# A change to a kernel

A Trainium2 kernel in raw Bass. Each change is traced through the code before it is run; then its result is given, and at the end why.

## The inputs

From the reference program:

~~~python
kernel_name = 'mk_xattn_ffn_d2_seqx_r4_07a3d7'
~~~

The reference program's inputs, by name, type and shape:

~~~text
x: float32 [4, 1024, 256]
ctx_1024: float32 [4, 154, 256]
mask_BxSxS2_ik1: int32 [4, 1024, 154]
mask_Bx1xSxS2_ff0: float32 [4, 1, 1024, 154]
L0_xattn_w_q: float32 [256, 256]
L0_xattn_b_q: float32 [256]
L0_xattn_w_k: float32 [256, 256]
L0_xattn_b_k: float32 [256]
L0_xattn_w_v: float32 [256, 256]
L0_xattn_b_v: float32 [256]
L0_xattn_w_o: float32 [256, 256]
L0_xattn_b_o: float32 [256]
L0_ffn_Wg: float32 [8, 256]
L0_ffn_W1: float32 [8, 512, 256]
L0_ffn_W2: float32 [8, 512, 256]
L0_ffn_W3: float32 [8, 256, 512]
L1_xattn_wo_w: float32 [256, 256]
L1_xattn_wo_b: float32 [256]
L1_ffn_w_gate: float32 [704, 256]
L1_ffn_w_up: float32 [704, 256]
L1_ffn_w_down: float32 [256, 704]
~~~

## The kernel

This version passes the check below. Parts that the changes do not touch are left out, as marked.

~~~python
from contextlib import ExitStack, contextmanager
import numpy as np
import concourse.bass as bass
from concourse import mybir
F32, F32R, BF16, I32, U32 = (mybir.dt.float32, mybir.dt.float32r, mybir.dt.bfloat16, mybir.dt.int32,
                             mybir.dt.uint32)
ALU = mybir.AluOpType
ACT = mybir.ActivationFunctionType
AX = mybir.AxisListType
P = 128
LOG_P = 7
B, S, D = 4, 1024, 256
# ... lines 13 to 15 left out
NT = TOK // P
BLK = 512
NB = TOK // BLK
TPB = BLK // P
KC = D // P
# ... lines 21 to 33 left out
def layer_norm(nc, sb, sem, stats, tag):
    total, gap, spread = sb("ln_total", [P, NT]), sb("ln_gap", [P, NT]), sb("ln_spread", [P, NT])
    var, sd, inv = sb("ln_var", [P, NT]), sb("ln_sd", [P, NT]), sb("ln_inv", [P, NT])
# ... lines 37 to 39 left out
    def vector(e):
# ... lines 41 to 62 left out
        e.scalar_tensor_tensor(out=shift[:], in0=total[:], scalar=-0.5, in1=rstd[:], op0=ALU.mult,
                               op1=ALU.mult).then_inc(norm_ready, 1)
# ... lines 65 to 76 left out
    def sem(name):
        used.append(nc.alloc_semaphore(name=prefix + name))
        return used[-1]
# ... lines 80 to 82 left out
def constants(nc, ident, ident_b):
    with ExitStack() as ctx:
        sem = ctx.enter_context(stage_semaphores(nc, "id_"))
        zeroed, drawn = sem("zeroed"), sem("drawn")
        block = ctx.enter_context(nc.Block())
        @block.gpsimd
        def _(e):
            e.memset(ident[:], 0.0).then_inc(zeroed, 1)
            e.wait_ge(zeroed, 1)
            e.affine_select(out=ident[:], in_=ident[:], compare_op=ALU.not_equal, fill=1.0, base=0,
                            pattern=[[-1, P]], channel_multiplier=1).then_inc(drawn, 1)
            e.wait_ge(drawn, 1)
            e.tensor_copy(ident_b[:], ident[:]).then_inc(drawn, 1)
def prepare_keys(nc, X, stats, x, ctxT, wkT, bk, wvT, bv, key_parts, v_dram):
    with ExitStack() as ctx:
        def sb(name, shape, dt=F32):
            return ctx.enter_context(nc.sbuf_tensor("pk_" + name, shape, dt))
        sem = ctx.enter_context(stage_semaphores(nc, "pk_"))
# ... lines 101 to 113 left out
        block = ctx.enter_context(nc.Block())
        @block.sync
        def _(e):
            e.dma_start(cT[:], ctxT.rearrange("(c p) t -> p c t", p=P)).then_inc(w_loaded, 16)
            e.dma_start(wk[:], wkT.rearrange("(c p) t -> p c t", p=P)).then_inc(w_loaded, 16)
            e.dma_start(wv[:], wvT.rearrange("(c p) t -> p c t", p=P)).then_inc(w_loaded, 16)
            e.dma_start(bks[:], bk).then_inc(w_loaded, 16)
            e.dma_start(bvs[:], bv.partition_broadcast(P)).then_inc(w_loaded, 16)
            for q in range(4):
                e.dma_start(X[:, q * 8:q * 8 + 8, :], x[q * 8:q * 8 + 8].rearrange("n p d -> p n d")
                            ).then_inc(x_loaded[q], 16)
            for l, steps in ((1, 4), (0, 8)):
                e.wait_ge(cut, steps)
                for i in range(3):
                    e.dma_start(key_parts[l, i].rearrange("(c p) t -> p c t", p=P), parts[l][:, i, :, :]
                                ).then_inc(stored, 16)
            e.wait_ge(v_taken, 2 * B)
            for b in range(B):
                e.dma_start(v_dram[b, 0:KM, :], vm[:, b, :]).then_inc(stored, 16)
                e.dma_start(v_dram[b, KM:SK, :], vr[:, b, :]).then_inc(stored, 16)
            e.wait_ge(stored, 16 * (6 + 2 * B))
        @block.tensor
        def _(e):
            e.wait_ge(w_loaded, 80)
            for m in range(KC):
                for a in range(2):
                    for c in range(KC):
                        mm = e.matmul(ps[:, 2 * m + a, 0:half], wk[:, c, m * P:(m + 1) * P],
                                      cT[:, c, a * half:(a + 1) * half], start=(c == 0), stop=(c == KC - 1))
                    mm.then_inc(k_ready, 1)
            for b in range(B):
                if b >= 2:
                    e.wait_ge(v_taken, 2 * (b - 1))
                for r, (lo, n) in enumerate(((0, KM), (KM, KR))):
                    for c in range(KC):
                        mm = e.matmul(ps[0:n, 4 + 2 * (b % 2) + r, 0:D], cT[:, c, b * SK + lo:b * SK + lo + n],
                                      wv[:, c, :], start=(c == 0), stop=(c == KC - 1))
                    mm.then_inc(v_ready, 1)
        @block.vector
        def _(e):
            e.wait_ge(w_loaded, 80)
            def split(src, p, n):
                e.tensor_copy(p[:, 0], src).then_inc(cut, 1)
                e.wait_ge(cut, n + 1)
                e.tensor_tensor(rest[:], src, p[:, 0], ALU.subtract).then_inc(cut, 1)
# ... lines 159 to 161 left out
                e.tensor_tensor(p[:, 2], rest[:], p[:, 1], ALU.subtract).then_inc(cut, 1)
                e.wait_ge(cut, n + 4)
            def quarter_stats(q):
                e.wait_ge(x_loaded[q], 16)
                with e.Fori(0, NT // 16) as i:
                    for t in range(4):
                        tile_stats(e, X, stats, q * (NT // 4) + 4 * i + t).then_inc(x_stats, 1)
            split(cT[:], parts[1], 0)
            quarter_stats(0)
            for m in range(KC):
                for a in range(2):
                    e.wait_ge(k_ready, 2 * m + a + 1)
                    e.tensor_scalar(kf[:, m, a * half:(a + 1) * half], ps[:, 2 * m + a, 0:half],
                                    bks[:, m:m + 1], DK ** -0.5, ALU.add, ALU.mult).then_inc(k_taken, 1)
# ... lines 176 to 186 left out
def prepare_queries(nc, X, stats, ident, query_parts, wqT=None, bq=None):
    tag = "q0_" if wqT is not None else "q1_"
    with ExitStack() as ctx:
        def sb(name, shape, dt=F32):
            return ctx.enter_context(nc.sbuf_tensor(tag + name, shape, dt))
        sem = ctx.enter_context(stage_semaphores(nc, tag))
        project = wqT is not None
        rstd, shift, norm_ready, ln_vector, ln_scalar = layer_norm(nc, sb, sem, stats, "")
# ... lines 195 to 197 left out
        tp = ctx.enter_context(nc.psum_tensor(tag + "tp", [P, 2, KC, BLK], F32))
        qp = ctx.enter_context(nc.psum_tensor(tag + "qp", [P, 2, KC, BLK], F32))
        src = qp if project else tp
        w_loaded, zero_bias = sem("w_loaded"), sem("zero_bias")
        xn_ready, tp_ready, xnT_ready, qp_ready = (sem(s) for s in ("xn_ready", "tp_ready", "xnT_ready", "qp_ready"))
# ... lines 203 to 205 left out
        block = ctx.enter_context(nc.Block())
        @block.sync
        def _(e):
            if project:
                e.dma_start(wq[:], wqT.rearrange("(c p) t -> p c t", p=P)).then_inc(w_loaded, 16)
                e.dma_start(bqs[:], bq).then_inc(w_loaded, 16)
            with e.Fori(0, NB // 2) as i:
                for k in range(2):
                    e.wait_ge(part2, 2 * i + k + 1)
                    for c in range(3):
                        e.dma_start(query_parts[c].rearrange("(m p) t -> p m t", p=P)[
                            :, :, bass.ts(2 * i + k, BLK)], parts[:, k, c, :, :]).then_inc(stored[k], 16)
            for k in range(2):
                e.wait_ge(stored[k], 48 * (NB // 2))
        @block.scalar
        def _(e):
# ... lines 222 to 224 left out
            def normalise(i, k):
                for t in range(TPB):
                    e.activation(xn[:, k, t, :], X[:, (2 * i + k) * TPB + t, :], ACT.Identity,
                                 bias=shift[:, bass.ds((2 * i + k) * TPB + t, 1)],
                                 scale=rstd[:, bass.ds((2 * i + k) * TPB + t, 1)]).then_inc(xn_ready, 1)
            with e.Fori(0, NB // 2) as i:
                for k in range(2):
                    e.wait_ge(tp_ready, 2 * i)
# ... lines 233 to 242 left out
        def _(e):
            if project:
                e.wait_ge(w_loaded, 32)
            with e.Fori(0, NB // 2) as i:
                for k in range(2):
# ... lines 248 to 253 left out
                    mm.then_inc(tp_ready, 1)
# ... lines 255 to 264 left out
        def _(e):
# ... lines 266 to 271 left out
            with e.Fori(0, NB // 2) as i:
                if project:
                    for k in range(2):
                        e.wait_ge(tp_ready, 2 * i + k + 1)
# ... lines 276 to 288 left out
def attention(nc, tag, X, stats, ident, ident_b, query_parts, key_parts, v_dram, mask, maskT, woT, bo, exact_mask, relu):
    MDT = F32R if exact_mask else BF16
    NMP = 2 if exact_mask else 1
    with ExitStack() as ctx:
        def sb(name, shape, dt=F32):
            return ctx.enter_context(nc.sbuf_tensor(tag + name, shape, dt))
        def pb(name, shape, dt=F32):
            return ctx.enter_context(nc.psum_tensor(tag + name, shape, dt))
        sem = ctx.enter_context(stage_semaphores(nc, tag))
# ... lines 298 to 347 left out
        block = ctx.enter_context(nc.Block())
# ... lines 349 to 408 left out
        def _(e):
# ... lines 410 to 421 left out
            e.tensor_copy(identm[:], ident[:]).then_inc(spread_set, 1)
            for j in range(4):
                e.tensor_copy(spread_f[0:32, 32 * j:32 * j + KR], ident[0:32, 0:KR]).then_inc(spread_set, 1)
            e.wait_ge(spread_set, 5)
            e.tensor_copy(spread[:], spread_f[:]).then_inc(spread_set, 1)
            def convert1(n, b, k):
# ... lines 428 to 432 left out
                e.tensor_scalar(M1[:, k], raw1[:, k], 0.0, NEG, ALU.is_equal, ALU.mult).then_inc(mask1_ready, 1)
            def convert2(n, b, k):
# ... lines 435 to 438 left out
                for m, (raw, out) in enumerate(pairs):
# ... lines 440 to 444 left out
                    else:
                        e.tensor_scalar(out[:, 0], raw, 0.0, NEG, ALU.is_equal, ALU.mult).then_inc(mask2_ready, 1)
# ... lines 447 to 473 left out
        def _(e):
# ... lines 475 to 527 left out
            def out(n, k, t, step, turned):
                T = TPB * n + t
# ... lines 530 to 553 left out
            def body(b, first, last):
                for k in range(2):
# ... lines 556 to 563 left out
                    for u in range(NU2):
# ... lines 565 to 574 left out
                        t, step = out_step(u)
# ... lines 576 to 583 left out
        def _(e):
# ... lines 585 to 600 left out
            def body(b, first, last):
                for k in range(2):
                    n = 2 * b + k
                    ahead, behind = not (last and k == 1), not (first and k == 0)
                    for u in range(NU2):
# ... lines 606 to 612 left out
                        t, step = out_step(u)
# ... lines 614 to 622 left out
        def _(e):
# ... lines 624 to 636 left out
            def cut_max(n, b, k):
# ... lines 638 to 642 left out
                e.tensor_scalar(p[0], rmax[:, k], -1.0, None, ALU.mult).then_inc(nparts_step, 1)
                e.wait_ge(nparts_step, 5 * n + 1)
                e.scalar_tensor_tensor(out=r[0], in0=rmax[:, k], scalar=-1.0, in1=p[0], op0=ALU.mult,
                                       op1=ALU.subtract).then_inc(nparts_step, 1)
# ... lines 647 to 649 left out
                e.tensor_tensor(r[1], r[0], p[1], ALU.subtract).then_inc(nparts_step, 1)
                e.wait_ge(nparts_step, 5 * n + 4)
                e.tensor_copy(p[2], r[1]).then_inc(nparts_step, 1)
            def normalise(T):
# ... lines 654 to 657 left out
                e.reciprocal(rsum[:], y[:, :, DK]).then_inc(rsum_ready, 1)
# ... lines 659 to 661 left out
                e.tensor_tensor(cn[:].rearrange("p (h d) -> p h d", h=H), y[:, :, 0:DK],
                                rsum[:].unsqueeze(2).to_broadcast([P, H, DK]), ALU.mult).then_inc(cn_ready, 1)
            def residual(T):
# ... lines 665 to 667 left out
                e.tensor_tensor(o[:], Y1[:, D:2 * D], bos[:], ALU.add).then_inc(o_taken, 1)
                e.wait_ge(o_taken, T + 1)
                e.scalar_tensor_tensor(out=X[:, T, :], in0=o[:], scalar=0.0, in1=X[:, T, :],
                                       op0=ALU.max if relu else ALU.add, op1=ALU.add).then_inc(x_ready, 1)
                e.wait_ge(x_ready, T + 1)
                tile_stats(e, X, stats, T).then_inc(x_stats, 1)
# ... lines 674 to 685 left out
            def body(b, first, last):
                if not first:
                    copy_keys(b)
                for k in range(2):
                    n = 2 * b + k
                    ahead, behind = not (last and k == 1), not (first and k == 0)
                    for u in range(NU2):
# ... lines 693 to 696 left out
                                cut_max(n + 1, b + k, 1 - k)
                        t, step = out_step(u)
                        if behind and step == 0:
                            normalise(TPB * (n - 1) + t)
                        if behind and step == 2:
                            residual(TPB * (n - 1) + t)
            batches(e, body)
            for t in range(TPB):
# ... lines 705 to 716 stand in the diff
        W3 = outer.enter_context(nc.sbuf_tensor("m_W3", [P, NE, FC, D], F32))
        best = outer.enter_context(nc.sbuf_tensor("m_best", [P, NT, 8], F32))
        best_i = outer.enter_context(nc.sbuf_tensor("m_best_i", [P, NT, 8], U32))
        row_of = outer.enter_context(nc.sbuf_tensor("m_row_of", [P, MB], U32))
        gate_of = outer.enter_context(nc.sbuf_tensor("m_gate_of", [P, MB], F32))
        expert_of = outer.enter_context(nc.sbuf_tensor("m_expert_of", [P, MB], I32))
# ... lines 723 to 729 stand in the diff
            return ctx.enter_context(nc.sbuf_tensor("r_" + name, shape, dt))
        sem = ctx.enter_context(stage_semaphores(nc, "r_"))
        rstd, shift, norm_ready, ln_vector, ln_scalar = layer_norm(nc, sb, sem, stats, "")
        xn, xnT, wg = sb("xn", [P, 2, TPB, D]), sb("xnT", [P, 2, KC, BLK]), sb("wg", [P, KC, NE])
        top, top_i = sb("top", [P, 2, TPB, 8]), sb("top_i", [P, 2, TPB, 8], U32)
        zero = sb("zero", [P, D])
        tp = ctx.enter_context(nc.psum_tensor("r_tp", [P, 2, KC, BLK], F32))
# ... lines 737 to 740 left out
        xn_ready, tp_ready, xnT_ready, lg_ready, best_ready, index_ready = (
            sem(s) for s in ("xn_ready", "tp_ready", "xnT_ready", "lg_ready", "best_ready", "index_ready"))
        acc_v = acc_dram[0:TOK].rearrange("(t p) d -> p t d", p=P)
        xn_v = xn_dram[0:TOK].rearrange("(t p) d -> p t d", p=P)
        block = ctx.enter_context(nc.Block())
        @block.sync
        def _(e):
            e.dma_start(wg[:], wgT.rearrange("(c p) t -> p c t", p=P)).then_inc(wg_loaded, 16)
            e.dma_start(acc_v, X[:]).then_inc(stored, 16)
            e.wait_ge(zeroed, 1)
            e.dma_start(acc_dram[TOK:TOK + P, :], zero[:]).then_inc(stored, 16)
            e.dma_start(xn_dram[TOK:TOK + P, :], zero[:]).then_inc(stored, 16)
            with e.Fori(0, NB // 2) as i:
                for k in range(2):
                    e.wait_ge(xn_ready, TPB * (2 * i + k + 1))
                    e.dma_start(xn_v[:, bass.ts(2 * i + k, TPB), :], xn[:, k]).then_inc(xn_stored[k], 16)
                    x = 2 * i + k
                    e.dma_start(W1[:, x], w1T[x].rearrange("(c p) f -> p c f", p=P)).then_inc(w_loaded, 16)
                    e.dma_start(W2[:, x], w2T[x].rearrange("(c p) f -> p c f", p=P)).then_inc(w_loaded, 16)
                    e.dma_start(W3[:, x], w3T[x].rearrange("(c p) f -> p c f", p=P)).then_inc(w_loaded, 16)
            e.wait_ge(stored, 48)
            for k in range(2):
                e.wait_ge(xn_stored[k], 16 * (NB // 2))
            e.wait_ge(w_loaded, 48 * NE)
        @block.scalar
        def _(e):
            ln_scalar(e)
            e.wait_ge(norm_ready, 1)
            with e.Fori(0, NB // 2) as i:
                for k in range(2):
                    e.wait_ge(tp_ready, 2 * i)
                    e.wait_ge(xn_stored[k], 16 * i)
                    for t in range(TPB):
                        T = (2 * i + k) * TPB + t
                        e.activation(xn[:, k, t, :], X[:, T, :], ACT.Identity, bias=shift[:, bass.ds(T, 1)],
                                     scale=rstd[:, bass.ds(T, 1)]).then_inc(xn_ready, 1)
        @block.tensor
        def _(e):
            e.wait_ge(wg_loaded, 16)
            with e.Fori(0, NB // 2) as i:
                for k in range(2):
# ... lines 782 to 787 left out
                    mm.then_inc(tp_ready, 1)
# ... lines 789 to 798 left out
        def _(e):
            e.memset(zero[:], 0.0).then_inc(zeroed, 1)
            ln_vector(e)
            with e.Fori(0, NB // 2) as i:
                for k in range(2):
                    e.wait_ge(tp_ready, 2 * i + k + 1)
# ... lines 805 to 807 left out
                for k in range(2):
# ... lines 809 to 818 left out
                    e.tensor_copy(best[:, bass.ts(n, TPB), :], top[:, k]).then_inc(kept, 1)
                    e.tensor_copy(best_i[:, bass.ts(n, TPB), :], top_i[:, k]).then_inc(kept, 1)
            e.wait_ge(kept, 2 * NB)
def sort_pairs(nc, ident, best, best_i, row_of, gate_of, expert_of):
    with ExitStack() as ctx:
        def sb(name, shape, dt=F32):
            return ctx.enter_context(nc.sbuf_tensor("s_" + name, shape, dt))
        sem = ctx.enter_context(stage_semaphores(nc, "s_"))
        count_i, count = sb("count_i", [P, P], I32), sb("count", [P, P])
        token_i, token1 = sb("token_i", [P, NT], I32), sb("token1", [P, NT])
        empty_i, empty = sb("empty_i", [P, 1], I32), sb("empty", [P, 1])
        before, ones = sb("before", [P, P], BF16), sb("ones", [P, P], BF16)
# ... lines 831 to 851 left out
        step, hot_ready, hot_used = sem("step"), sem("hot_ready"), sem("hot_used")
        block = ctx.enter_context(nc.Block())
        @block.gpsimd
        def _(e):
            e.iota(count_i[:], pattern=[[1, P]], base=0, channel_multiplier=0).then_inc(drawn, 1)
            e.iota(token_i[:], pattern=[[P, NT]], base=1, channel_multiplier=1).then_inc(drawn, 1)
            e.iota(empty_i[:], pattern=[[0, 1]], base=TOK, channel_multiplier=1).then_inc(drawn, 1)
            e.memset(before_f[:], 0.0).then_inc(drawn, 1)
            e.memset(ones[:], 1.0).then_inc(const_ready, 1)
            e.memset(zeros[:], 0.0).then_inc(const_ready, 1)
            e.memset(ones_f[:], 1.0).then_inc(const_ready, 1)
            e.wait_ge(drawn, 4)
            e.affine_select(out=before_f[:], in_=before_f[:], compare_op=ALU.is_ge, fill=1.0, base=0,
                            pattern=[[-1, P]], channel_multiplier=1).then_inc(drawn, 1)
            e.wait_ge(drawn, 5)
            e.tensor_copy(before[:], before_f[:]).then_inc(const_ready, 1)
            e.tensor_copy(count[:], count_i[:]).then_inc(const_ready, 1)
            e.tensor_copy(token1[:], token_i[:]).then_inc(const_ready, 1)
            e.tensor_copy(empty[:], empty_i[:]).then_inc(const_ready, 1)
        @block.scalar
        def _(e):
            e.wait_ge(diff_ready, 1)
            e.activation(ediff[:], diff[:], ACT.Exp).then_inc(ediff_ready, 1)
        @block.tensor
        def _(e):
            e.wait_ge(const_ready, 7)
            e.wait_ge(both_ready, 1)
            m = both[:].rearrange("p t e -> p (t e)")
            e.matmul(ps[:, 0, 0:NT * NE], before[:], m, start=True, stop=True)
            e.matmul(ps[:, 1, 0:NT * NE], ones[:], m, start=True, stop=True).then_inc(counts_ready, 1)
            e.matmul(ps[:, 2, 0:P], zeros[:], zeros[:], start=True, stop=False, skip_group_check=True)
            e.matmul(ps[:, 2, P:2 * MB], zeros[:], zeros[:, 0:2 * MB - P], start=False, stop=False,
                     skip_group_check=True)
            with e.Fori(0, NT // 2) as i:
                for k in range(2):
                    e.wait_ge(hot_ready, 3 * TOP * (2 * i + k + 1))
                    for c in range(TOP):
                        mm = e.matmul(ps[:, 2, 0:2 * MB], who[:, k, c, :],
                                      what[:, k, c].rearrange("p a b -> p (a b)"), start=False, stop=False,
                                      skip_group_check=True)
                    mm.then_inc(hot_used, 1)
        @block.vector
        def _(e):
            steps = [0]
            def chain(ins):
                steps[0] += 1
                ins.then_inc(step, 1)
                e.wait_ge(step, steps[0])
            e.tensor_tensor(diff[:], best[:, :, 1], best[:, :, 0], ALU.subtract).then_inc(diff_ready, 1)
# ... lines 901 to 905 left out
            e.tensor_tensor(both[:], one_hot[:, 0], one_hot[:, 1], ALU.add).then_inc(both_ready, 1)
# ... lines 907 to 933 left out
            chain(e.tensor_tensor(passed[:], b_end[:].unsqueeze(1).to_broadcast([P, MB, NE]),
                                  count[:, 0:MB].unsqueeze(2).to_broadcast([P, MB, NE]), ALU.is_le))
            chain(e.tensor_reduce(passed_n[:], passed[:], AX.X, ALU.add))
            chain(e.tensor_scalar(expert_of[:], passed_n[:], float(NE - 1), None, ALU.min))
            with e.Fori(0, NT // 2) as i:
                for k in range(2):
                    T = 2 * i + k
                    e.wait_ge(hot_used, 2 * i)
                    for c in range(TOP):
                        no = block_no[:, c, bass.ds(T, 1)]
                        e.tensor_scalar(who[:, k, c, :], count[:], in_block[:, c, bass.ds(T, 1)], None,
                                        ALU.is_equal).then_inc(hot_ready, 1)
                        e.tensor_scalar(what[:, k, c, 0], count[:, 0:MB], no, token1[:, bass.ds(T, 1)],
                                        ALU.is_equal, ALU.mult).then_inc(hot_ready, 1)
                        e.tensor_scalar(what[:, k, c, 1], count[:, 0:MB], no, gate[:, c, bass.ds(T, 1)],
                                        ALU.is_equal, ALU.mult).then_inc(hot_ready, 1)
            e.wait_ge(hot_used, NT)
            chain(e.tensor_copy(gate_of[:], ps[:, 2, MB:2 * MB]))
            chain(e.tensor_scalar(filled[:], ps[:, 2, 0:MB], 0.0, None, ALU.is_equal))
            chain(e.tensor_scalar(row_f[:], filled[:], empty[:, 0:1], -1.0, ALU.mult, ALU.add))
# ... lines 954 to 960 stand in the diff
        def pb(name, shape):
            return ctx.enter_context(nc.psum_tensor("e_" + name, shape, F32))
        sem = ctx.enter_context(stage_semaphores(nc, "e_"))
        row_in, row_out = sb("row_in", [P, 2, 1], U32), sb("row_out", [P, 2, 1], U32)
        xg, xgT = sb("xg", [P, 2, D]), sb("xgT", [P, 2, KC, P])
        act, hid, hidT = sb("act", [P, 2, FE]), sb("hid", [P, 2, FE]), sb("hidT", [P, 2, FC, P])
        y = sb("y", [P, 2, D])
        xt = pb("xt", [P, BLK])
        h1, h2 = pb("h1", [P, 2, BLK]), pb("h2", [P, 2, BLK])
        ht, yp = pb("ht", [P, BLK]), pb("yp", [P, BLK])
        gathered = [sem(f"gathered{k}") for k in range(2)]
        in_ready, out_ready, xt_ready, xgT_ready, h_ready, act_ready, hid_ready, ht_ready, hidT_ready, yp_ready, \
            y_ready, added, x_stats = (sem(s) for s in (
# ... lines 974 to 979 stand in the diff
                    body(e, j, j % 2, j // 2)
                with e.Fori(1, (MB - 4) // 2) as i:
                    body(e, 2 * i + 1, 1, i)
                    body(e, 2 * i + 2, 0, i + 1)
                for j in range(MB - 3, MB):
                    body(e, j, j % 2, j // 2)
            return run
        def is_first(j):
            return isinstance(j, int) and j == 0
        def there(j, ahead):
            return not (isinstance(j, int) and j + ahead >= MB)
        def late(j, n):
            return not (isinstance(j, int) and j < n)
        block = ctx.enter_context(nc.Block())
        @block.gpsimd
        def _(e):
            def gather(j, k):
# ... lines 997 to 999 left out
                e.indirect_dma_start(out=xg[:, k, :], out_offset=None, in_=xn_dram,
                                     in_offset=bass.IndirectOffsetOnAxis(ap=row_in[:, k, :], axis=0)
                                     ).then_inc(gathered[k], 16)
            def add(j, k):
# ... lines 1004 to 1007 left out
                e.indirect_dma_start(out=acc_dram, out_offset=bass.IndirectOffsetOnAxis(ap=row_out[:, k, :], axis=0),
                                     in_=y[:, k, :], in_offset=None, compute_op=ALU.add).then_inc(added, 16)
            def body(e, j, k, nth):
                if there(j, 2):
                    gather(j + 2, k)
                if not is_first(j):
                    add(j - 1, 1 - k)
            gather(0, 0)
            gather(1, 1)
            blocks(body)(e)
            add(MB - 1, 1)
# ... lines 1019 to 1024 stand in the diff
                            acc_dram[0:TOK].rearrange("(q t p) d -> q p t d", q=4, p=P)[q]).then_inc(loaded[q], 16)
        @block.tensor
        def _(e):
            def turn_x(j, k, nth):
                e.wait_ge(gathered[k], 16 * (nth + 1))
                if late(j, 1):
                    e.wait_ge(xgT_ready, j)
                for c in range(KC):
                    mm = e.transpose(xt[:, c * P:(c + 1) * P], xg[:, k, c * P:(c + 1) * P], ident[:])
                mm.then_inc(xt_ready, 1)
            def hidden(j, k):
                x = e.value_load(expert_of[0:1, bass.ds(j, 1)], min_val=0, max_val=NE - 1)
# ... lines 1037 to 1039 left out
                for h, W in ((h1, W1), (h2, W2)):
                    for c in range(KC):
                        mm = e.matmul(h[:, k, :], xgT[:, k, c, :],
                                      W[:, bass.ds(x, 1), c, :].rearrange("p e f -> p (e f)"), start=(c == 0),
# ... lines 1044 to 1073 left out
        def _(e):
            def context(j, k):
                e.wait_ge(xt_ready, j + 1)
                if late(j, 2):
                    e.wait_ge(h_ready, 2 * (j - 1))
                e.activation(xgT[:, k].rearrange("p c t -> p (c t)"), xt[:, 0:D], ACT.Copy).then_inc(xgT_ready, 1)
            def body(e, j, k, nth):
                e.wait_ge(h_ready, 2 * j + 1)
                if late(j, 2):
                    e.wait_ge(hid_ready, j - 1)
                e.activation(act[:, k, :], h1[:, k, :], ACT.Silu).then_inc(act_ready, 1)
                if there(j, 1):
                    context(j + 1, 1 - k)
                e.wait_ge(ht_ready, j + 1)
                if late(j, 2):
                    e.wait_ge(yp_ready, j - 1)
                e.activation(hidT[:, k].rearrange("p c t -> p (c t)"), ht[:], ACT.Copy).then_inc(hidT_ready, 1)
            context(0, 0)
            blocks(body)(e)
        @block.vector
        def _(e):
            def row_for_gather(j, k, nth):
                if late(j, 2):
                    e.wait_ge(gathered[k], 16 * nth)
                e.tensor_copy(row_in[:, k, :], row_of[:, bass.ds(j, 1)]).then_inc(in_ready, 1)
            def out(j, k):
                if late(j, 2):
                    e.wait_ge(added, 16 * (j - 1))
                e.tensor_copy(row_out[:, k, :], row_of[:, bass.ds(j, 1)]).then_inc(out_ready, 1)
# ... lines 1103 to 1108 stand in the diff
                e.wait_ge(act_ready, j + 1)
                e.wait_ge(h_ready, 2 * j + 2)
                if late(j, 2):
                    e.wait_ge(ht_ready, j - 1)
# ... lines 1113 to 1118 stand in the diff
            out(MB - 1, 1)
            for q in range(4):
                e.wait_ge(loaded[q], 16)
                with e.Fori(0, NT // 16) as i:
# ... lines 1123 to 1169 stand in the diff
                n = P if f < FIC - 1 else LAST
# ... lines 1171 to 1211 stand in the diff
        @block.scalar
        def _(e):
            for i, (_, m, n, out) in enumerate(jobs):
# ... lines 1215 to 1221 stand in the diff
        def pb(name, shape):
# ... lines 1223 to 1229 stand in the diff
        q_h = [quantiser(sb, f"qh{k}", FI) for k in range(2)]
        xq, xqT = sb("xq", [P, 2, D]), sb("xqT", [P, 2, KC, P])
        act, hid, hq, hqT = sb("act", [P, 2, FI]), sb("hid", [P, FI]), sb("hq", [P, 2, FI]), sb("hqT", [P, 2, FIC, P])
        o = sb("o", [P, 2, D])
        gate, up = pb("gate", [P, 2, BLK]), pb("up", [P, 2, BLK])
        xt, ht, yp = pb("xt", [P, BLK]), pb("ht", [P, 2, BLK]), pb("yp", [P, BLK])
        xn_ready, x_measured, x_step, xq_ready, xt_ready, xqT_ready, x_chain = (sem(s) for s in (
            "xn_ready", "x_measured", "x_step", "xq_ready", "xt_ready", "xqT_ready", "x_chain"))
        gu_ready, act_ready, hid_ready, h_chain, h_rounded, hq_ready, ht_ready, hqT_ready = (sem(s) for s in (
            "gu_ready", "act_ready", "hid_ready", "h_chain", "h_rounded", "hq_ready", "ht_ready", "hqT_ready"))
        yp_ready, o_ready = sem("yp_ready"), sem("o_ready")
        stored = [sem(f"stored{k}") for k in range(2)]
        def late(t, n):
            return not (isinstance(t, int) and t < n)
        def steps(body):
# ... lines 1245 to 1255 left out
        block = ctx.enter_context(nc.Block())
        @block.scalar
        def _(e):
            ln_scalar(e)
            e.wait_ge(norm_ready, 1)
            def normalise(t, k):
                if late(t, 2):
                    e.wait_ge(x_measured, t - 1)
                e.activation(xn[:, k, :], X[:, t, :], ACT.Identity, bias=shift[:, bass.ds(t, 1)],
                             scale=rstd[:, bass.ds(t, 1)]).then_inc(xn_ready, 1)
            def x_T(t, k):
                e.wait_ge(xt_ready, t + 1)
                if late(t, 2):
                    e.wait_ge(gu_ready, 2 * (t - 1))
                e.activation(xqT[:, k].rearrange("p c t -> p (c t)"), xt[:, 0:D], ACT.Copy).then_inc(xqT_ready, 1)
            def silu(t, k):
                e.wait_ge(gu_ready, 2 * t + 1)
# ... lines 1273 to 1276 left out
            def h_T(t, k):
# ... lines 1278 to 1283 left out
                e.activation(hqT[0:LAST, k, 5, :], ht[0:LAST, 1, P:2 * P], ACT.Copy).then_inc(hqT_ready, 1)
# ... lines 1285 to 1299 left out
        def _(e):
            ln_vector(e)
            def measure_x(t, k):
# ... lines 1303 to 1305 left out
                count = [6 * t]
                def chain(ins):
                    count[0] = count[0] + 1
                    ins.then_inc(x_chain, 1)
                    e.wait_ge(x_chain, count[0])
                fp4_measure(e, q_x[k], xn[:, k, :], chain).then_inc(x_measured, 1)
            def hidden(t, k):
                e.wait_ge(act_ready, t + 1)
                e.wait_ge(gu_ready, 2 * t + 2)
                if late(t, 1):
                    e.wait_ge(h_rounded, t)
                e.tensor_tensor(hid[:].rearrange("p (a f) -> p a f", a=2), up[:, :, 0:HALF],
                                act[:, k, :].rearrange("p (a f) -> p a f", a=2), ALU.mult).then_inc(hid_ready, 1)
# ... lines 1319 to 1321 left out
                count = [8 * t]
                def chain(ins):
                    count[0] = count[0] + 1
                    ins.then_inc(h_chain, 1)
                    e.wait_ge(h_chain, count[0])
                chain(fp4_measure(e, q_h[k], hid[:], chain))
                fp4_round(e, q_h[k], chain).then_inc(h_rounded, 1)
            def residual(t, k, half):
# ... lines 1330 to 1332 left out
                e.tensor_tensor(o[:, k, :], yp[:, 0:D], X[:, t, :], ALU.add).then_inc(o_ready, 1)
# ... lines 1334 to 1344 left out
        def _(e):
            def finish_x(t, k):
                e.wait_ge(x_measured, t + 1)
                if late(t, 2):
                    e.wait_ge(xt_ready, t - 1)
                count = [2 * t]
                def chain(ins):
                    count[0] = count[0] + 1
                    ins.then_inc(x_step, 1)
                    e.wait_ge(x_step, count[0])
                chain(fp4_round(e, q_x[k], chain))
                fp4_rescale(e, q_x[k], xq[:, k, :]).then_inc(xq_ready, 1)
            def finish_hidden(t, k):
                e.wait_ge(h_rounded, t + 1)
                if late(t, 2):
                    e.wait_ge(ht_ready, t - 1)
                fp4_rescale(e, q_h[k], hq[:, k, :]).then_inc(hq_ready, 1)
            def body(e, t, k, half):
                if there(t, 2):
                    finish_x(t + 2, k)
                if there(t, 0):
                    finish_hidden(t, k)
            finish_x(0, 0)
            finish_x(1, 1)
            steps(body)(e)
        @block.tensor
        def _(e):
# ... lines 1372 to 1378 left out
            def gate_up(t, k):
                e.wait_ge(xqT_ready, t + 1)
                for s, (ps, read) in enumerate(((gate, act_ready), (up, hid_ready))):
# ... lines 1382 to 1388 left out
                    mm.then_inc(gu_ready, 1)
# ... lines 1390 to 1417 left out
            steps(body)(e)
        @block.sync
        def _(e):
            def body(e, t, k, half):
                if there(t, -2):
                    e.wait_ge(o_ready, t - 1)
                    e.dma_start(y[t - 2], o[:, k, :]).then_inc(stored[k], 16)
            steps(body)(e)
            for k in range(2):
                e.wait_ge(stored[k], 16 * (NT // 2))
def xattn_ffn_kernel(nc, a, out):
    with ExitStack() as ctx:
        X = ctx.enter_context(nc.sbuf_tensor("X", [P, NT, D], F32))
        stats = ctx.enter_context(nc.sbuf_tensor("stats", [P, NT, 6], F32))
        ident = ctx.enter_context(nc.sbuf_tensor("ident", [P, P], F32))
        ident_b = ctx.enter_context(nc.sbuf_tensor("ident_b", [P, P], BF16))
        def dram(name, shape, dt=F32):
            return nc.dram_tensor(name, shape, dt, kind="Internal").ap()
        key_parts = dram("key_parts", (2, 3, D, CTX), BF16)
# ... lines 1437 to 1442 stand in the diff
        prepare_queries(nc, X, stats, ident, query_parts, a["wqT"], a["bq"])
# ... lines 1444 to 1450 stand in the diff
                      a["mask1"].rearrange("b o (t p) s -> (b o t) p s", p=P),
# ... lines 1452 to 1458 stand in the diff
                def _(e):
                    e.dma_start(y.rearrange("n p d -> p n d"), X[:]).then_inc(dbg, 16)
                    e.wait_ge(dbg, 16)
STAGES = 4
def kernel(**inputs):
    import numpy as _np
    import concourse.bacc as _bacc
# ... lines 1466 to 1469 left out
    laid = {
# ... lines 1471 to 1476 left out
        "wgT": arr("L0_ffn_Wg").T, "w1T": arr("L0_ffn_W1").transpose(0, 2, 1),
        "w2T": arr("L0_ffn_W2").transpose(0, 2, 1), "w3T": arr("L0_ffn_W3").transpose(0, 2, 1),
# ... lines 1479 to 1491 left out
~~~

## The check

Each version is built for the chip and then run in the instruction-level simulator with its race detector on. The run must end, and the outputs must be finite and agree with the reference within bounds. A version can fail by a data race, a semaphore race, a deadlock, NaN or inf, wrong values, a read of memory that it has not written, or a refusal by the build. The simulator fills memory that was never written with NaN and refuses most reads of bytes that still belong to an earlier tile.

## Change 1, to the kernel above

~~~diff
--- before.py
+++ after.py
@@ -705,12 +705,56 @@
                 normalise(TPB * (NB - 1) + t)
                 residual(TPB * (NB - 1) + t)
             e.wait_ge(x_stats, NT)
+FI = 704
+FIC = -(-FI // P)
+LAST = FI - (FIC - 1) * P
+HALF = FI // 2
+QB = 16
+ROUND = 1.5 * 2.0 ** 22
+TIE_DOWN = 1.0 - 2.0 ** -22
+EXPONENT = 0x7F800000
+def quantiser(sb, name, width):
+    blocks = [sb(f"{name}_{s}", [P, width // QB]) for s in ("amax", "scale", "inv")]
+    return (*blocks, sb(f"{name}_v", [P, width]), sb(f"{name}_m", [P, width]))
+def by_block(ap):
+    return ap.rearrange("p (b q) -> p b q", q=QB)
+def over_block(q, ap):
+    return ap.unsqueeze(2).to_broadcast([P, q[0].shape[1], QB])
+def fp4_measure(e, q, src, chain):
+    amax, scale, inv, v, m = q
+    chain(e.tensor_reduce(amax[:], by_block(src), AX.X, ALU.max, apply_absolute_value=True))
+    chain(e.tensor_scalar(scale[:], amax[:], 1.0 / 6.0, 1e-12, ALU.mult, ALU.max))
+    chain(e.reciprocal(inv[:], scale[:]))
+    chain(e.tensor_scalar(inv[:], inv[:], TIE_DOWN, None, ALU.mult))
+    chain(e.tensor_tensor(by_block(v[:]), by_block(src), over_block(q, inv[:]), ALU.mult))
+    chain(e.tensor_scalar(m[:].bitcast(I32), v[:].bitcast(I32), EXPONENT, None, ALU.bitwise_and))
+    return e.tensor_scalar(m[:], m[:], 1.0, ROUND, ALU.max, ALU.mult)
+def fp4_round(e, q, chain):
+    v, m = q[3:]
+    chain(e.tensor_tensor(v[:], v[:], m[:], ALU.add))
+    return e.tensor_tensor(v[:], v[:], m[:], ALU.subtract)
+def fp4_rescale(e, q, out):
+    return e.tensor_tensor(by_block(out), by_block(q[3][:]), over_block(q, q[1][:]), ALU.mult)
+GU, DN = 2 * FIC * D, KC * FI
+def fp4_weights(fw):
+    return (fw[:, 0:GU].rearrange("p (a d) -> p a d", d=D),
+            fw[:, GU:GU + DN].rearrange("p (a f) -> p a f", f=FI))
+def load_fp4_weights(e, fw, w_gate, w_up, w_down, loaded):
+    gu, dn = fp4_weights(fw)
+    for s, w in enumerate((w_gate, w_up)):
+        e.dma_start(gu[:, s * FIC:s * FIC + FIC - 1, :],
+                    w[0:(FIC - 1) * P, :].rearrange("(f p) d -> p f d", p=P)).then_inc(loaded, 16)
+        e.dma_start(gu[0:LAST, s * FIC + FIC - 1, :], w[(FIC - 1) * P:FI, :]).then_inc(loaded, 16)
+    for c in range(KC):
+        e.dma_start(dn[:, c, :], w_down[c * P:(c + 1) * P, :]).then_inc(loaded, 16)
 NE, FE = 8, 512
 FC = FE // P
 TOP = 2
 MB = (TOP * TOK + NE * (P - 1)) // P + 1
 assert MB % 2 == 0
-def mixture_of_experts(nc, X, stats, ident, xn_dram, acc_dram, wgT, w1T, w2T, w3T):
+WSHARE = -(-(GU + DN) // (MB // 2 - 3) // QB) * QB
+FW = WSHARE * (MB // 2 - 3)
+def mixture_of_experts(nc, X, stats, ident, xn_dram, acc_dram, wgT, w1T, w2T, w3T, fw, w_gate, w_up, w_down):
     with ExitStack() as outer:
         W1 = outer.enter_context(nc.sbuf_tensor("m_W1", [P, NE, KC, FE], F32))
         W2 = outer.enter_context(nc.sbuf_tensor("m_W2", [P, NE, KC, FE], F32))
@@ -723,7 +767,8 @@
         w_loaded = outer.enter_context(nc.semaphore("m_w_loaded"))
         route(nc, X, stats, ident, xn_dram, acc_dram, wgT, w1T, w2T, w3T, W1, W2, W3, best, best_i, w_loaded)
         sort_pairs(nc, ident, best, best_i, row_of, gate_of, expert_of)
-        experts(nc, X, stats, ident, xn_dram, acc_dram, W1, W2, W3, row_of, gate_of, expert_of)
+        experts(nc, X, stats, ident, xn_dram, acc_dram, W1, W2, W3, row_of, gate_of, expert_of, fw,
+                w_gate, w_up, w_down)
 def route(nc, X, stats, ident, xn_dram, acc_dram, wgT, w1T, w2T, w3T, W1, W2, W3, best, best_i, w_loaded):
     with ExitStack() as ctx:
         def sb(name, shape, dt=F32):
@@ -954,7 +999,8 @@
             chain(e.tensor_tensor(row_f[:], row_f[:], ps[:, 2, 0:MB], ALU.add))
             chain(e.tensor_tensor(row_f[:], row_f[:], filled[:], ALU.add))
             chain(e.tensor_copy(row_of[:], row_f[:]))
-def experts(nc, X, stats, ident, xn_dram, acc_dram, W1, W2, W3, row_of, gate_of, expert_of):
+def experts(nc, X, stats, ident, xn_dram, acc_dram, W1, W2, W3, row_of, gate_of, expert_of, fw,
+            w_gate, w_up, w_down):
     with ExitStack() as ctx:
         def sb(name, shape, dt=F32):
             return ctx.enter_context(nc.sbuf_tensor("e_" + name, shape, dt))
@@ -974,6 +1020,8 @@
                 "in_ready", "out_ready", "xt_ready", "xgT_ready", "h_ready", "act_ready", "hid_ready", "ht_ready",
                 "hidT_ready", "yp_ready", "y_ready", "added", "x_stats"))
         loaded = [sem(f"loaded{q}") for q in range(4)]
+        fw_zeroed, fw_loaded, fw_step = sem("fw_zeroed"), sem("fw_loaded"), sem("fw_step")
+        share = quantiser(sb, "share", WSHARE)
         def blocks(body):
             def run(e):
                 for j in range(3):
@@ -1019,6 +1067,8 @@
             e.wait_ge(added, 16 * MB)
         @block.sync
         def _(e):
+            e.wait_ge(fw_zeroed, 1)
+            load_fp4_weights(e, fw, w_gate, w_up, w_down, fw_loaded)
             e.wait_ge(added, 16 * MB)
             for q in range(4):
                 e.dma_start(X[:, q * (NT // 4):(q + 1) * (NT // 4), :],
@@ -1103,6 +1153,19 @@
                 e.wait_ge(yp_ready, j + 1)
                 e.tensor_scalar(y[:, k, :], yp[:, 0:D], gate_of[:, bass.ds(j, 1)], None, ALU.mult
                                 ).then_inc(y_ready, 1)
+            count = [0]
+            def chain(ins):
+                ins.then_inc(fw_step, 1)
+                count[0] = count[0] + 1
+                e.wait_ge(fw_step, count[0])
+            def quantise_share(i, part):
+                src = fw[:, bass.ts(i, WSHARE)]
+                if part == 0:
+                    count[0] = 10 * i
+                    chain(fp4_measure(e, share, src, chain))
+                else:
+                    chain(fp4_round(e, share, chain))
+                    chain(fp4_rescale(e, share, src))
             def body(e, j, k, nth):
                 if there(j, 2):
                     row_for_gather(j + 2, k, nth + 1)
@@ -1113,6 +1176,11 @@
                 e.tensor_tensor(hid[:, k, :], h2[:, k, :], act[:, k, :], ALU.mult).then_inc(hid_ready, 1)
                 if not is_first(j):
                     out(j - 1, 1 - k)
+                if isinstance(j, int) and j == 2:
+                    e.wait_ge(fw_loaded, 96)
+                if not isinstance(j, int):
+                    quantise_share(nth - 1 - (1 - k), 1 - k)
+            e.memset(fw[:], 0.0).then_inc(fw_zeroed, 1)
             row_for_gather(0, 0, 0)
             row_for_gather(1, 1, 0)
             blocks(body)(e)
@@ -1123,47 +1191,12 @@
                     for t in range(4):
                         tile_stats(e, X, stats, q * (NT // 4) + 4 * i + t).then_inc(x_stats, 1)
             e.wait_ge(x_stats, NT)
-FI = 704
-FIC = -(-FI // P)
-LAST = FI - (FIC - 1) * P
-HALF = FI // 2
-QB = 16
-ROUND = 1.5 * 2.0 ** 22
-TIE_DOWN = 1.0 - 2.0 ** -22
-EXPONENT = 0x7F800000
-def quantiser(sb, name, width):
-    blocks = [sb(f"{name}_{s}", [P, width // QB]) for s in ("amax", "scale", "inv")]
-    return (*blocks, sb(f"{name}_v", [P, width]), sb(f"{name}_m", [P, width]))
-def by_block(ap):
-    return ap.rearrange("p (b q) -> p b q", q=QB)
-def over_block(q, ap):
-    return ap.unsqueeze(2).to_broadcast([P, q[0].shape[1], QB])
-def fp4_measure(e, q, src, chain):
-    amax, scale, inv, v, m = q
-    chain(e.tensor_reduce(amax[:], by_block(src), AX.X, ALU.max, apply_absolute_value=True))
-    chain(e.tensor_scalar(scale[:], amax[:], 1.0 / 6.0, 1e-12, ALU.mult, ALU.max))
-    chain(e.reciprocal(inv[:], scale[:]))
-    chain(e.tensor_scalar(inv[:], inv[:], TIE_DOWN, None, ALU.mult))
-    chain(e.tensor_tensor(by_block(v[:]), by_block(src), over_block(q, inv[:]), ALU.mult))
-    chain(e.tensor_scalar(m[:].bitcast(I32), v[:].bitcast(I32), EXPONENT, None, ALU.bitwise_and))
-    return e.tensor_scalar(m[:], m[:], 1.0, ROUND, ALU.max, ALU.mult)
-def fp4_round(e, q, chain):
-    v, m = q[3:]
-    chain(e.tensor_tensor(v[:], v[:], m[:], ALU.add))
-    return e.tensor_tensor(v[:], v[:], m[:], ALU.subtract)
-def fp4_rescale(e, q, out):
-    return e.tensor_tensor(by_block(out), by_block(q[3][:]), over_block(q, q[1][:]), ALU.mult)
-def quantise_weights(nc, ident, w_gate, w_up, w_down, wguT, wdT):
+def transpose_weights(nc, ident, fw, wguT, wdT):
     with ExitStack() as ctx:
-        def sb(name, shape, dt=F32):
-            return ctx.enter_context(nc.sbuf_tensor("w_" + name, shape, dt))
         sem = ctx.enter_context(stage_semaphores(nc, "w_"))
-        gu = sb("gu", [P, 2 * FIC, D])
-        dn = sb("dn", [P, KC, FI])
-        q_gu, q_dn = quantiser(sb, "qgu", 2 * FIC * D), quantiser(sb, "qdn", KC * FI)
+        gu, dn = fp4_weights(fw)
         tp = ctx.enter_context(nc.psum_tensor("w_tp", [P, 8, BLK], F32))
-        cleared, loaded, step, gu_ready, dn_ready, tp_ready, tp_read = (
-            sem(s) for s in ("cleared", "loaded", "step", "gu_ready", "dn_ready", "tp_ready", "tp_read"))
+        tp_ready, tp_read = sem("tp_ready"), sem("tp_read")
         jobs = []
         for s in range(2):
             for f in range(FIC):
@@ -1171,41 +1204,14 @@
                 for c in range(KC):
                     jobs.append((gu[0:n, s * FIC + f, c * P:(c + 1) * P], P, n,
                                  wguT[:, c, s * FI + f * P:s * FI + f * P + n]))
-        n_gu = len(jobs)
         for c in range(KC):
             for f in range(FIC):
                 n = P if f < FIC - 1 else LAST
                 jobs.append((dn[:, c, f * P:f * P + n], n, P, wdT[0:n, f, c * P:(c + 1) * P]))
         block = ctx.enter_context(nc.Block())
-        @block.sync
-        def _(e):
-            for c in range(KC):
-                e.dma_start(dn[:, c, :], w_down[c * P:(c + 1) * P, :]).then_inc(loaded, 16)
-            e.wait_ge(cleared, 1)
-            for s, w in enumerate((w_gate, w_up)):
-                e.dma_start(gu[:, s * FIC:s * FIC + FIC - 1, :],
-                            w[0:(FIC - 1) * P, :].rearrange("(f p) d -> p f d", p=P)).then_inc(loaded, 16)
-                e.dma_start(gu[0:LAST, s * FIC + FIC - 1, :], w[(FIC - 1) * P:FI, :]).then_inc(loaded, 16)
-        @block.vector
-        def _(e):
-            steps = [0]
-            def chain(ins):
-                steps[0] += 1
-                ins.then_inc(step, 1)
-                e.wait_ge(step, steps[0])
-            e.memset(gu[:], 0.0).then_inc(cleared, 1)
-            e.wait_ge(loaded, 96)
-            for q, w, ready in ((q_gu, gu[:].rearrange("p a d -> p (a d)"), gu_ready),
-                                (q_dn, dn[:].rearrange("p a d -> p (a d)"), dn_ready)):
-                chain(fp4_measure(e, q, w, chain))
-                chain(fp4_round(e, q, chain))
-                fp4_rescale(e, q, w).then_inc(ready, 1)
         @block.tensor
         def _(e):
-            e.wait_ge(gu_ready, 1)
             for i, (src, m, n, _) in enumerate(jobs):
-                if i == n_gu:
-                    e.wait_ge(dn_ready, 1)
                 if i >= 8:
                     e.wait_ge(tp_read, i - 7)
                 e.transpose(tp[0:m, i % 8, 0:n], src, ident[0:src.shape[0], 0:src.shape[0]]).then_inc(tp_ready, 1)
@@ -1215,7 +1221,7 @@
                 e.wait_ge(tp_ready, i + 1)
                 e.activation(out, tp[0:m, i % 8, 0:n], ACT.Copy).then_inc(tp_read, 1)
             e.wait_ge(tp_read, len(jobs))
-def fp4_feed_forward(nc, X, stats, ident, w_gate, w_up, w_down, y):
+def fp4_feed_forward(nc, X, stats, ident, fw, y):
     with ExitStack() as ctx:
         def sb(name, shape, dt=F32):
             return ctx.enter_context(nc.sbuf_tensor("f_" + name, shape, dt))
@@ -1223,7 +1229,7 @@
             return ctx.enter_context(nc.psum_tensor("f_" + name, shape, F32))
         sem = ctx.enter_context(stage_semaphores(nc, "f_"))
         wguT, wdT = sb("wguT", [P, KC, 2 * FI]), sb("wdT", [P, FIC, D])
-        quantise_weights(nc, ident, w_gate, w_up, w_down, wguT, wdT)
+        transpose_weights(nc, ident, fw, wguT, wdT)
         rstd, shift, norm_ready, ln_vector, ln_scalar = layer_norm(nc, sb, sem, stats, "f_")
         xn = sb("xn", [P, 2, D])
         q_x = [quantiser(sb, f"qx{k}", D) for k in range(2)]
@@ -1437,6 +1443,7 @@
         query_parts = dram("query_parts", (3, D, TOK), BF16)
         v_dram = dram("v_dram", (B, SK, D))
         xn_dram, acc_dram = dram("xn_dram", (TOK + P, D)), dram("acc_dram", (TOK + P, D))
+        fw = ctx.enter_context(nc.sbuf_tensor("fw", [P, FW], F32))
         constants(nc, ident, ident_b)
         prepare_keys(nc, X, stats, a["x"].rearrange("b (t p) d -> (b t) p d", p=P), a["ctxT"], a["wkT"], a["bk"],
                      a["wvT"], a["bv"], key_parts, v_dram)
@@ -1444,7 +1451,8 @@
         attention(nc, "a0_", X, stats, ident, ident_b, query_parts, key_parts[0], v_dram,
                   a["mask0"].rearrange("b (t p) s -> (b t) p s", p=P), a["mask0T"], a["woT"], a["bo"], False, False)
         if STAGES >= 2:
-            mixture_of_experts(nc, X, stats, ident, xn_dram, acc_dram, a["wgT"], a["w1T"], a["w2T"], a["w3T"])
+            mixture_of_experts(nc, X, stats, ident, xn_dram, acc_dram, a["wgT"], a["w1T"], a["w2T"], a["w3T"],
+                           fw, a["w_gate"], a["w_up"], a["w_down"])
         if STAGES >= 3:
             prepare_queries(nc, X, stats, ident, query_parts)
             attention(nc, "a1_", X, stats, ident, ident_b, query_parts, key_parts[1], a["ctx"],
@@ -1452,7 +1460,7 @@
                       a["mask1T"], a["wo1T"], a["bo1"], True, True)
         y = out.rearrange("b (t p) d -> (b t) p d", p=P)
         if STAGES >= 4:
-            fp4_feed_forward(nc, X, stats, ident, a["w_gate"], a["w_up"], a["w_down"], y)
+            fp4_feed_forward(nc, X, stats, ident, fw, y)
         else:
             with nc.semaphore("dbg") as dbg, nc.Block() as block:
                 @block.sync
~~~

### Trace

1. Hunks in order.
   - The FP4 constants and helpers move above the expert stage. `GU`, `DN`, `fp4_weights`, `load_fp4_weights`, `WSHARE` and `FW` are new.
   - `mixture_of_experts` and `experts` take `fw` and three weights.
   - `experts` gains semaphores `fw_zeroed`, `fw_loaded`, `fw_step` and the buffers `share`.
   - The sync block gains one wait and six DMAs. The vector block gains a memset, `quantise_share` and a wait at j == 2.
   - `quantise_weights` becomes `transpose_weights`, without its sync and vector blocks and without the tensor waits.
   - `fp4_feed_forward` takes `fw`, which is now allocated at kernel level. The calls follow.

2. Constants. `TOK` is B*S = 4096, so NT = 32. MB = (8192 + 1016)//128 + 1 = 71 + 1 = 72, which is even. FIC = 6, LAST = 64, GU = 2*6*256 = 3072, DN = 2*704 = 1408, together 4480. MB//2 - 3 = 33. -4480//33 = -136, and -136//16 = -9, so WSHARE = 9*16 = 144 and FW = 144*33 = 4752. That covers 4480 with 272 padding columns. All names are defined above their use at module level (`P`, `KC`, `D`, `TOK` earlier).

3. Do the 33 shares each get visited once? The loop `e.Fori(1, (MB - 4) // 2)` is Fori(1, 34), i = 1..33.
   - First trip: body(3, 1, 1) gives `nth - 1 - (1 - k)` = 1-1-0 = 0, part 0. Then body(4, 0, 2) gives 2-1-1 = 0, part 1.
   - i = 17: 16 part 0, then 18-2 = 16 part 1.
   - i = 33: 32 part 0, then 34-2 = 32 part 1. Last slice is 4608..4752, exactly FW.
   
   The integer j values 0, 1, 2 and 69, 70, 71 skip the call. Coverage is complete and in bounds.

4. Are chain counts consistent? Part 0 sets `count[0] = 10 * i`. `fp4_measure` chains six instructions and its returned seventh is chained outside, giving 7. Part 1 adds the inner add (8), the subtract (9) and the rescale (10). The next share starts at 10*(i+1). For share 0 the waits are 1..10. For share 16 they are 161..170. For share 32 they are 321..330. Part 1 reuses the value left by part 0 while the body is being emitted for the same i, so it holds the right expression. Every increment is waited for before the next one, so one wait cannot be met by another increment.

5. Does a quantisation block straddle different rows of the weights? Share edges are multiples of 144 = 9*16, so 16-wide blocks stay aligned. GU = 3072 and a row of 704 = 44*16 are multiples of 16 as well. Each block therefore holds the same 16 elements as under the removed whole-width call. Nothing changes numerically.

6. Who writes every byte of `fw` before reading? `e.memset(fw[:], 0.0).then_inc(fw_zeroed, 1)` covers all 4752 columns on all 128 partitions. Partitions 64..127 of the last gate and up chunk and the padding remain zero. A zero block gives amax 0, scale 1e-12, inv near 1e12, product 0, m = ROUND: finite throughout.

7. Are memset, DMA and quantisation ordered? Sync does `e.wait_ge(fw_zeroed, 1)` before any load. The gate and up loads are two DMAs each and the down loads are two, six in all, 96 increments. The vector engine executes `e.wait_ge(fw_loaded, 96)` in the j == 2 body, before the Fori. The Trainium skill's DMA page says partial counts prove nothing while the full increment means the data has landed; 96 is the total of all six, so no partial mix can meet it. DMAs write disjoint parts. Ordered.

8. Deadlock? The memset comes first on the vector queue and waits for nothing. Sync's first wait needs only that. Its later `e.wait_ge(added, 16 * MB)` follows the loads, which need no other engine. Vector at j == 2 waits only on those loads; gpsimd, tensor and scalar merely stall. The chain waits need only vector's own completions. No cycle.

9. Same-engine hazards around the additions. The vector page warns that its pipeline drain does not make a read after write safe without a semaphore. Each of the ten instructions is followed by its wait, including in-place `inv`, `v` and `m`, and the rescale that writes `src`. The next share overwrites `v` only after wait 10. The surrounding `hid`, `row_out` and `y` writes touch other buffers, and their own waits are unmoved.

10. The removed waits. `transpose_weights` has neither `gu_ready` nor `dn_ready`. The last write of `fw` is share 32's rescale, and vector waits fw_step 330 on it before the body for j = 69. The expert Block ends, then the second query and attention stages run, before tensor reads `fw`. The writer has completed before its block can end, just as `ident` crosses stages. Nobody writes `fw` in between, as it is allocated for the whole kernel. `tp` use retains `tp_read` at i - 7.

11. Layout in the reader. `fp4_weights` gives gu as [P, 12, 256] and dn as [P, 2, 704], the views the loads use too. Jobs slice `gu[0:n, s * FIC + f, ...]`, with n = 64 for the last chunk. `src.shape[0]` works on the sliced access pattern. `n_gu` has no remaining reader.

12. Operand legality. The quantiser works SBUF to SBUF on vector, 4-byte types, with a register-held column offset in units of 144 elements, 576 bytes, 4-byte aligned. Dynamic slicing followed by rearrange already occurs with `W[:, bass.ds(x, 1), c, :]`. All start at partition 0, so two SBUF inputs share a quadrant.

13. Space. `fw` costs 4752*4 = 19008 bytes throughout. The expert stage: X 32768, stats and identities 1536, fw 19008, W1..W3 98304, kept vectors 2912, stage buffers about 18440, share 3*36 + 2*576 = 1260. That is about 174 KB (decimal) against the roughly 208 KiB the SBUF page allows. The final stage loses gu, dn and their quantisers. The attention buffers are left out, so that total cannot be formed; it grows by 19008 bytes.

14. Weighing. Counts, indices, zero fill, orderings and cross-stage hand-over all close. The riskiest new access is the in-place rescale and read of `fw[:, bass.ts(i, WSHARE)]`, closed by `e.wait_ge(fw_loaded, 96)` and the chained `fw_step` waits. The residue is unseen attention space. The forecast is a pass.

Verdict before the run: it passes the check (chance of passing: 85 in 100).

### Result

The version passed the check.

## Why change 1 passed

A near version failed with a data race:

~~~text
RaceCondition: Single-core race (core 0)
READ(fw) without proper synchronization with prior op WRITE(fw) that updates e_fw_loaded to 16, but this READ only waited on e_fw_loaded >= 0 since its last clear or decrement (8 increments before that are not counted). The prior op is SDMA packets on HWDGE queue of SP (qSPDynamicHW) engines 0,1,2,3,4,5,6,7,8,9,10,11,12,13,14,15 (#371 on engine 0).
[cut]
~~~

From that version to this one:

~~~diff
--- before.py
+++ after.py
@@ -1177,4 +1177,6 @@
                 if not is_first(j):
                     out(j - 1, 1 - k)
+                if isinstance(j, int) and j == 2:
+                    e.wait_ge(fw_loaded, 96)
                 if not isinstance(j, int):
                     quantise_share(nth - 1 - (1 - k), 1 - k)
~~~

The weak place is the new read of `fw` on the vector queue. Six DMAs on the sync queue fill it, four from the gate and up loop and two from the down loop, each adding 16 to `fw_loaded`. `quantise_share` then reads `fw[:, bass.ts(i, WSHARE)]` inside the Fori, first at j = 3. The only vector wait on those loads is `e.wait_ge(fw_loaded, 96)`, emitted in the static body for j = 2. 6 * 16 = 96, so every load has landed before share 0.

The near version lacks exactly those two lines. Its message says a READ(fw) waited on `e_fw_loaded >= 0` after a WRITE(fw) by SDMA packets of the SP queue. The reading instruction is not named; likely it is the first `tensor_reduce` of `fp4_measure`. The wait on `fw_zeroed` does not help there, since it orders memset before loads, not loads before reads.

The rule comes from the message and from the Trainium skill's DMA page: of a DMA's own count, only the full completion increment shows that the data has landed, and here the read must be ordered after a wait for it. After that, the ten chained `fw_step` waits per share order the in-place rewrite. How the near version behaves on a chip was not run.

The trace in hindsight. The forecast was right. Step 7 decided it: six loads, 96 increments, and the wait at j == 2 ahead of the loop; the near version's race confirms that this wait is what orders the reads. Recounted: 33 shares of 144 columns make 4752, shares 0, 16 and 32 use counts 1..10, 161..170 and 321..330, and the expert stage sums to 174236 bytes. Step 10 rested on left-out code for stage ends and for what lies between the stages, and step 13 left the attention total open. The pass settles both for the simulator and the build.

To carry over. When a load moves to another stage and its consumer moves into a pipelined loop, find the wait on the load semaphore that the consumer is ordered after, check that it precedes the first trip that reads, and check that its value is the sum over every DMA.
